# A change to a kernel

A Trainium2 kernel in Tile for eight cores. Each change is traced through the code before it is run; then its result is given, and at the end why.

## The inputs

From the reference program:

~~~python
kernel_name = 'mk_sandwich_d1_jaxref_r8_552990'
~~~

The reference program's inputs, by name, type and shape, before any split over the cores:

~~~text
L0_attn_values: bfloat16 [8, 256, 128]
L0_attn_input_weights: bfloat16 [128, 128]
L0_attn_output_weight: bfloat16 [128, 128]
L0_ffn_centroids: bfloat16 [8, 128]
L0_ffn_ln_g: bfloat16 [8, 128]
L0_ffn_ln_b: bfloat16 [8, 128]
L0_ffn_W1: bfloat16 [8, 128, 512]
L0_ffn_b1: bfloat16 [8, 512]
L0_ffn_W2: bfloat16 [8, 512, 128]
L0_ffn_b2: bfloat16 [8, 128]
~~~

## The kernel

This version passes the check below.

~~~python
import math
import numpy as np
from concourse import bass, mybir
from concourse.libnrt import (
    PhysicalAddress,
    get_dma_mask_from_physical,
    logical_to_physical_core_id,
)
F32 = mybir.dt.float32
F16 = mybir.dt.float16
I32 = mybir.dt.int32
BF16 = mybir.dt.bfloat16
I16 = mybir.dt.int16
AF = mybir.ActivationFunctionType
OP = mybir.AluOpType
AX = mybir.AxisListType
ET = mybir.EngineType
EPS = 1e-5
CORES = ("core_a", "core_b", "hbm")
def input_shard_spec():
    return {"L0_attn_values": (CORES, None, None)}
GAIN = 16.0
def _attn_table():
    stds = np.array([1.0, 2.0, 4.0, 8.0])
    p = np.arange(128)[:, None]
    tab = np.zeros((128, 4, 257), np.float64)
    for j, s in enumerate(stds):
        even = 2 * (p - np.arange(128)[None, :]) + s
        odd = 2 * (p - np.arange(129)[None, :]) + 1 + s
        dist = np.concatenate([even, odd], axis=1)
        tab[:, j, :] = GAIN * np.exp(-0.5 * (dist / s) ** 2) / (s * math.sqrt(2.0 * math.pi))
    return tab.astype(np.float16).reshape(128, 4 * 257)
def kernel(tc, ins, outs):
    nc = tc.nc
    out = outs[0]
    v, s, g, pe = nc.vector, nc.scalar, nc.gpsimd, nc.tensor
    tab_d = nc.inline_tensor(_attn_table(), "gauss")
    engines = {ET.PE, ET.Activation, ET.DVE, ET.Pool, ET.SP}
    with (
        tc.sbuf_pool(name="c", bufs=1) as C,
        tc.psum_pool(name="ps", bufs=1) as PS,
        tc.manual_schedule(engines=engines),
    ):
        def sb(name, shape, dt=F32):
            return C.tile(shape, dt, name=name)
        def ps(name, bank, shape, dt=F32):
            return PS.tile(shape, dt, name=name, tag=f"b{bank}")
        x = sb("x", [128, 2, 128], BF16)
        nc.sync.dma_start(
            out=x[:].rearrange("p t d -> p (t d)"),
            in_=ins["L0_attn_values"][0].rearrange("(p t) d -> p (t d)", t=2),
        )
        win = sb("win", [128, 128], BF16)
        s.dma_start(out=win[:], in_=ins["L0_attn_input_weights"][:, :])
        tab = sb("tab", [128, 4, 257], F16)
        nc.sync.dma_start(out=tab[:].rearrange("p j c -> p (j c)"), in_=tab_d[:, :])
        wout = sb("wout", [128, 128], BF16)
        nc.sync.dma_start(out=wout[:], in_=ins["L0_attn_output_weight"][:, :])
        ones = sb("ones", [128, 128], BF16)
        v.memset(ones[:], 1.0)
        eps_t = {}
        for i, val in enumerate((EPS, EPS * EPS)):
            eps_t[val] = sb(f"eps{i}", [128, 1])
            v.memset(eps_t[val][:], val)
        prm = sb("prm", [128, 4, 128], BF16)
        v.memset(prm[:], 0.0)
        b1 = sb("b1", [128, 512], BF16)
        v.memset(b1[:], 0.0)
        nc.sync.dma_start(out=prm[0:8, 1, :], in_=ins["L0_ffn_ln_g"][:, :])
        w1 = sb("w1", [128, 8, 512], BF16)
        w2 = sb("w2", [128, 8, 4, 128], BF16)
        w1d = ins["L0_ffn_W1"].rearrange("e d f -> d e f")
        w2d = ins["L0_ffn_W2"].rearrange("e (m c) d -> m e (c d)", c=4)
        for h in range(4):
            es = slice(2 * h, 2 * h + 2)
            nc.sync.dma_start(out=w1[:, es, :], in_=w1d[:, es, :])
        for h in range(4):
            es = slice(2 * h, 2 * h + 2)
            nc.sync.dma_start(out=w2[:, es].rearrange("m e c d -> m e (c d)"), in_=w2d[:, es, :])
        warm = sb("warm", [128, 1])
        s.activation(warm[:], ones[:, 0:1], AF.Abs_reciprocal_sqrt)
        ident = sb("ident", [128, 128], BF16)
        g.affine_select(ident[:], ones[:], [[-1, 128]], OP.is_equal, 0.0, base=0, channel_multiplier=1)
        ident16 = sb("ident16", [128, 128], F16)
        g.affine_select(ident16[:], ones[:], [[-1, 128]], OP.is_equal, 0.0, base=0, channel_multiplier=1)
        g.dma_start(out=prm[0:8, 0, :], in_=ins["L0_ffn_centroids"][:, :])
        g.dma_start(out=b1[0:8, :], in_=ins["L0_ffn_b1"][:, :])
        g.dma_start(out=prm[0:8, 2, :], in_=ins["L0_ffn_ln_b"][:, :])
        g.dma_start(out=prm[0:8, 3, :], in_=ins["L0_ffn_b2"][:, :])
        woutp = sb("woutp", [128, 128], BF16)
        g.tensor_copy(
            woutp[:].rearrange("o (j a e) -> o j a e", j=4, a=2),
            wout[:].rearrange("o (a j e) -> o j a e", a=2, j=4),
        )
        cmat = sb("cmat", [128, 128], BF16)
        g.tensor_scalar(cmat[:], ident[:], 1.0, -1.0 / 128, OP.mult, OP.add)
        tri = sb("tri", [128, 128], BF16)
        g.affine_select(tri[:], ones[:], [[1, 128]], OP.is_gt, 0.0, base=0, channel_multiplier=-1)
        base3 = sb("base3", [128, 2, 8], BF16)
        g.iota(base3[:], [[0, 2], [2, 8]], base=0, channel_multiplier=0, allow_small_or_imprecise_dtypes=True)
        first8 = sb("first8", [128, 2, 8])
        g.iota(first8[:], [[0, 2], [-1, 8]], base=8, channel_multiplier=0, allow_small_or_imprecise_dtypes=True)
        code = sb("code", [128, 512], I16)
        g.iota(code[:].rearrange("p (a b) -> p a b", a=8), [[256, 8], [1, 64]], base=0, channel_multiplier=0)
        sel = sb("sel", [128, 8, 64], BF16)
        g.tensor_copy(sel[:], ident[:, 0:8].unsqueeze(2).to_broadcast([128, 8, 64]))
        zj = ps("zj", 7, [128, 4, 128])
        def stats(src, name):
            st = sb(name, [128, 2, 3])
            v.bn_stats(st[:].rearrange("p a b -> p (a b)"), src)
            return st
        def rsqrt(st, name, mul=1.0, eps=EPS):
            r = sb(name, [128, 2])
            s.activation(r[:], st[:, :, 2], AF.Abs_reciprocal_sqrt, bias=eps_t[eps][:], scale=mul / 128)
            return r
        st1 = stats(x[:].rearrange("p t d -> p d t"), "st1")
        xm = sb("xm", [128, 2, 128], F16)
        for t in range(2):
            v.tensor_scalar(xm[:, t], x[:, t], st1[:, t, 1:2], 1.0 / GAIN, OP.subtract, OP.mult)
        r1 = rsqrt(st1, "r1")
        tpw = ps("tpw", 2, [128, 2, 128], BF16)
        pe.transpose(tpw[:, 0, :], win[:], ident[:])
        winT = sb("winT", [128, 128], BF16)
        s.activation(
            winT[:].rearrange("i (j a e) -> i j a e", j=4, a=2),
            tpw[:, 0, :].rearrange("i (a j e) -> i j a e", a=2, j=4),
            AF.Copy,
        )
        xnT = [sb(f"xnT{t}", [128, 128], F16) for t in range(2)]
        tpn = [ps(f"tpn{t}", t, [128, 128], F16) for t in range(2)]
        pe.transpose(tpn[0][:], xm[:, 0, :], ident16[:])
        pe.transpose(tpn[1][:], xm[:, 1, :], ident16[:])
        s.copy(xnT[0][:], tpn[0][:])
        v.tensor_copy(xnT[1][:], tpn[1][:])
        v_ps = [ps(f"v_ps{t}", 3 + t, [128, 128]) for t in range(2)]
        pe.matmul(v_ps[0][:], lhsT=xnT[0][:], rhs=winT[:], start=True, stop=True)
        cc_ps = ps("cc_ps", 1, [128, 5, 8])
        pe.matmul(cc_ps[:, 0, :], lhsT=prm[:, 0, :], rhs=ident[:, 0:8], start=True, stop=True)
        pe.matmul(v_ps[1][:], lhsT=xnT[1][:], rhs=winT[:], start=True, stop=True)
        cTr = sb("cTr", [128, 8], BF16)
        v.tensor_copy(cTr[:], cc_ps[:, 0, :])
        vh = [sb(f"vh{t}", [128, 128], F16) for t in range(2)]
        s.activation(vh[0][:], v_ps[0][:], AF.Copy, scale=r1[:, 0:1])
        v.tensor_scalar(vh[1][:], v_ps[1][:], r1[:, 1:2], None, OP.mult)
        pe.transpose(tpw[:, 1, :], woutp[:], ident[:])
        woutT = sb("woutT", [128, 128], BF16)
        s.copy(woutT[:], tpw[:, 1, :])
        pe.matmul(cc_ps[:, 1, :], lhsT=cmat[:], rhs=cTr[:], start=True, stop=True)
        cT = sb("cT", [128, 2, 8], BF16)
        v.tensor_copy(cT[:, 0, :], cc_ps[:, 1, :])
        v.tensor_tensor(cT[:, 1, :], cc_ps[:, 1, :], cT[:, 0, :], OP.subtract)
        at_ps = [ps(f"at_ps{t}", 5 + t, [128, 128]) for t in range(2)]
        def mix(kb):
            for j in range(4):
                for t in range(2):
                    off = 0 if t == kb else (129 if kb == 0 else 128)
                    pe.matmul(
                        at_ps[t][32 * j : 32 * j + 32, :],
                        lhsT=vh[kb][:, 32 * j : 32 * j + 32],
                        rhs=tab[:, j, off : off + 128],
                        start=kb == 0, stop=kb == 1, tile_position=(0, 32 * j), skip_group_check=True,
                    )
        mix(0)
        mix(1)
        ah = [sb(f"ah{t}", [128, 128], F16) for t in range(2)]
        v.tensor_copy(ah[0][:], at_ps[0][:])
        s.copy(ah[1][:], at_ps[1][:])
        w1v = w1[:].rearrange("d e (m c) -> d e c m", c=4)
        b1v = b1[:].rearrange("e (m c) -> e c m", c=4)
        h_ps, hps = {}, {}
        def onehot(e, n):
            return ident[:, e : e + 1].to_broadcast([128, n])
        def bias_b(pair):
            if pair < 3:
                hp = ps(f"h_ps{pair}", (3, 4, 2)[pair], [128, 4, 2, 64])
                h_ps[pair] = [hp[:, f] for f in range(4)]
                hps[pair] = hp
            else:
                hp = hps[3] = ps("h_ps3", 1, [128, 2, 2, 64])
                h_ps[pair] = [hp[:, 0], hp[:, 1]] + [zj[:, 2 + f].rearrange("p (i c) -> p i c", i=2) for f in range(2)]
            for f in range(4):
                pe.matmul(
                    h_ps[pair][f], lhsT=b1v[:, f, :],
                    rhs=ident[:, 2 * pair : 2 * pair + 2].unsqueeze(2).to_broadcast([128, 2, 64]),
                    start=f == 0 or (pair == 3 and f == 2), stop=False, skip_group_check=True,
                )
        def bias_l(pair):
            for i in range(2):
                e = 2 * pair + i
                for f in range(4):
                    pe.matmul(
                        h_ps[pair][f][:, i], lhsT=w1v[:, e, f, :], rhs=bTh[:, e : e + 1].to_broadcast([128, 64]),
                        start=False, stop=False, skip_group_check=True,
                    )
        for i in range(2):
            pe.matmul(cc_ps[:, 2, :], lhsT=woutp[:], rhs=cT[:, i, :], start=i == 0, stop=i == 1)
        wc = sb("wc", [128, 8], F16)
        v.tensor_copy(wc[:], cc_ps[:, 2, :])
        bias_b(0)
        a_ps = ps("a_ps", 0, [128, 2, 128])
        for t in range(2):
            pe.matmul(a_ps[:, t], lhsT=ah[t][:], rhs=woutT[:], start=True, stop=True)
        l1_ps = ps("l1_ps", 5, [128, 2, 8])
        for t in range(2):
            for i in range(2):
                pe.matmul(l1_ps[:, t, :], lhsT=xnT[t][:], rhs=cT[:, i, :], start=i == 0, stop=i == 1)
        l2_ps = ps("l2_ps", 6, [128, 2, 8])
        for t in range(2):
            pe.matmul(l2_ps[:, t, :], lhsT=ah[t][:], rhs=wc[:], start=True, stop=True)
        for i in range(2):
            pe.matmul(cc_ps[:, 3 + i, :], lhsT=prm[:, 1 + i, :], rhs=ident[:, 0:8], start=True, stop=True)
        l1 = sb("l1", [128, 2, 8])
        s.activation(l1[:], l1_ps[:], AF.Copy, scale=GAIN)
        l2 = sb("l2", [128, 2, 8])
        s.copy(l2[:], l2_ps[:])
        st2 = stats(a_ps[:].rearrange("p t d -> p d t"), "st2")
        bTh = sb("bTh", [128, 8], BF16)
        s.copy(bTh[:], cc_ps[:, 4, :])
        ra = rsqrt(st2, "ra")
        gbT = sb("gbT", [128, 2, 8])
        s.copy(gbT[:], cc_ps[:, 3:5, :])
        gT, bT = gbT[:, 0, :], gbT[:, 1, :]
        bias_b(1)
        bias_l(0)
        bb_ps = ps("bb_ps", 6, [128, 4, 128])
        for b in range(4):
            pe.matmul(bb_ps[:, b], lhsT=sel[:, 2 * b : 2 * b + 2, :], rhs=prm[:, 3, :], start=b == 0, stop=True, skip_group_check=True)
        b2b = sb("b2b", [128, 4, 128])
        s.copy(b2b[:], bb_ps[:])
        bias_l(1)
        lg = sb("lg", [128, 2, 8])
        g.tensor_tensor(lg[:], l2[:], ra[:].unsqueeze(2).to_broadcast([128, 2, 8]), OP.mult)
        g.tensor_tensor(lg[:], lg[:], l1[:], OP.add)
        x2p = sb("x2p", [128, 2, 128])
        for t in range(2):
            v.scalar_tensor_tensor(x2p[:, t], a_ps[:, t], ra[:, t : t + 1], x[:, t], OP.mult, OP.add)
        mx = sb("mx", [128, 2])
        v.tensor_reduce(mx[:], lg[:], AX.X, OP.max)
        ge = sb("ge", [128, 2, 8], BF16)
        v.tensor_tensor(ge[:], lg[:], mx[:].unsqueeze(2).to_broadcast([128, 2, 8]), OP.is_ge)
        rk_ps = ps("rk_ps", 5, [128, 2, 8])
        cnt_ps = zj[:, 0, 0:8]
        pe.matmul(rk_ps[:], lhsT=ones[:], rhs=base3[:], start=True, stop=False, skip_group_check=True)
        pe.matmul(rk_ps[:, 0:2, :], lhsT=tri[:], rhs=ge[:], start=False, stop=False, skip_group_check=True)
        pe.matmul(rk_ps[:, 1, :], lhsT=ones[:, 0:128], rhs=ge[:, 0, :], start=False, stop=True, skip_group_check=True)
        for t in range(2):
            pe.matmul(cnt_ps, lhsT=ones[:, 0:128], rhs=ge[:, t, :], start=t == 0, stop=t == 1)
        st3 = stats(x2p[:].rearrange("p t d -> p d t"), "st3")
        rx = rsqrt(st3, "rx", 1.0 + EPS, EPS * EPS)
        nm3 = sb("nm3", [128, 2])
        g.tensor_scalar(nm3[:], st3[:, :, 1], -1.0, 0.0, OP.mult, OP.add)
        tk = sb("tk", [128, 2, 128], BF16)
        xc = sb("xc", [128, 128])
        sl = sb("sl", [128, 2, 8])
        slot = sb("slot", [128, 2])
        v.tensor_tensor(sl[:], rk_ps[:], ge[:], OP.mult)
        v.tensor_scalar(xc[:], x2p[:, 0], st3[:, 0, 1:2], None, OP.subtract)
        v.tensor_reduce(slot[:], sl[:], AX.X, OP.add)
        s.activation(tk[:, 0], xc[:], AF.Copy, scale=rx[:, 0:1])
        g.tensor_scalar(tk[:, 1], x2p[:, 1], nm3[:, 1:2], rx[:, 1:2], OP.add, OP.mult)
        P = sb("P", [128, 2, 512], BF16)
        for t in range(2):
            v.tensor_scalar(P[:, t], code[:], slot[:, t : t + 1], None, OP.is_equal)
        rt = rsqrt(st3, "rt")
        fl = sb("fl", [128, 2])
        flag = sb("flag", [128, 1], I32)
        v.tensor_reduce(fl[:, 0:1], cnt_ps, AX.X, OP.max)
        v.tensor_reduce(fl[:, 1:2], cnt_ps, AX.X, OP.add)
        v.tensor_scalar(fl[:, 0:1], fl[:, 0:1], 64.0, None, OP.is_gt)
        v.scalar_tensor_tensor(flag[:], fl[:, 1:2], 256.0, fl[:, 0:1], OP.not_equal, OP.add)
        bias_b(2)
        bias_l(2)
        bias_b(3)
        bias_l(3)
        xs_ps = [ps(f"xs_ps{i}", 5 * i, [128, 4, 64]) for i in range(2)]
        for t in range(2):
            for i in range(2):
                pe.matmul(xs_ps[i][:].rearrange("p a b -> p (a b)"), lhsT=tk[:, t], rhs=P[:, t, 256 * i : 256 * i + 256], start=t == 0, stop=t == 1)
        xs = sb("xs", [128, 8, 64], BF16)
        for i in range(4):
            es, ls = slice(2 * i, 2 * i + 2), slice(2 * (i % 2), 2 * (i % 2) + 2)
            v.tensor_tensor(xs[:, es], xs_ps[i // 2][:, ls], gT[:, es].unsqueeze(2).to_broadcast([128, 2, 64]), OP.mult)
        S = [sb(f"S{t}", [128, 4, 128], BF16) for t in range(2)]
        S_ps = ps("S_ps", 6, [128, 2, 4, 128], BF16)
        for t in range(2):
            for b in range(4):
                pe.transpose(S_ps[:, t, b], P[:, t, 128 * b : 128 * b + 128], ident[:])
        s.copy(S[0][:], S_ps[:, 0])
        tr = sb("tr", [128, 2, 128], BF16)
        for t in range(2):
            g.tensor_scalar(tr[:, t], x2p[:, t], nm3[:, t : t + 1], rt[:, t : t + 1], OP.add, OP.mult)
        x2 = sb("x2", [128, 2, 128])
        mr = sb("mr", [128, 2])
        g.tensor_tensor(mr[:], st2[:, :, 1], ra[:], OP.mult)
        g.tensor_scalar(mr[:], mr[:], -1.0, 0.0, OP.mult, OP.add)
        for t in range(2):
            g.tensor_scalar(x2[:, t], x2p[:, t], mr[:, t : t + 1], 1.0, OP.add, OP.mult)
        h = sb("h", [128, 4, 4, 2, 64], BF16)
        y_ps = [ps(f"y_ps{i}", (0, 5, 3, 4)[i], [128, 128]) for i in range(4)]
        y = sb("y", [128, 4, 128], BF16)
        for e in range(8):
            for f in range(4):
                pe.matmul(h_ps[e // 2][f][:, e % 2], lhsT=w1v[:, e, f, :], rhs=xs[:, e, :], start=False, stop=True, skip_group_check=True)
        def h_src(b, lo, hi):
            if b < 3:
                return hps[b][:, lo:hi]
            return hps[3][:] if lo == 0 else zj[:, 2:4].rearrange("p f (i c) -> p f i c", i=2)
        def relu_act(b, lo=0, hi=4):
            s.activation(h[:, b, lo:hi], h_src(b, lo, hi), AF.Relu)
        def relu_dve(b, lo=0, hi=4):
            v.tensor_scalar(h[:, b, lo:hi], h_src(b, lo, hi), 0.0, None, OP.max)
        relu_act(0, 0, 2)
        relu_act(0, 2, 4)
        relu_dve(1)
        relu_act(2)
        relu_dve(3, 0, 2)
        relu_act(3, 2, 4)
        s.copy(S[1][:], S_ps[:, 1])
        for b in range(4):
            for f in range(4):
                for i in range(2):
                    e = 2 * b + i
                    pe.matmul(
                        y_ps[b][64 * i : 64 * i + 64, :], lhsT=h[:, b, f, i, :], rhs=w2[:, e, f, :],
                        start=f == 0, stop=f == 3, tile_position=(0, 64 * i), skip_group_check=True,
                    )
        for t in range(2):
            pe.matmul(zj[:, t], lhsT=ident[:], rhs=tr[:, t], start=t == 0, stop=False, skip_group_check=True)
        for b in range(4):
            v.tensor_tensor(y[:, b], y_ps[b][:], b2b[:, b], OP.add)
        z_ps = zj[:, 0:2]
        for b in range(4):
            for t in range(2):
                pe.matmul(z_ps[:, t], lhsT=S[t][:, b, :], rhs=y[:, b], start=False, stop=t == 1 and b == 3, skip_group_check=True)
        over = nc.values_load(flag[0:1, 0:1], engines=[ET.PE, ET.Activation, ET.DVE], min_val=0, max_val=2)
        with tc.If(over != 0):
            cand = sb("cand", [128, 2, 8])
            v.tensor_tensor(cand[:], ge[:], first8[:], OP.mult)
            top = sb("top", [128, 2])
            v.tensor_reduce(top[:], cand[:], AX.X, OP.max)
            one = sb("one", [128, 2, 8])
            v.tensor_tensor(one[:], cand[:], top[:].unsqueeze(2).to_broadcast([128, 2, 8]), OP.is_ge)
            xn_ps = ps("xnf_ps", 0, [128, 2, 128], BF16)
            for t in range(2):
                pe.transpose(xn_ps[:, t, :], tk[:, t, :], ident[:])
            xnf = sb("xnf", [128, 256], BF16)
            s.copy(xnf[:], xn_ps[:].rearrange("p t d -> p (t d)"))
            zf = sb("zf", [128, 2, 128])
            v.tensor_copy(zf[:], tr[:])
            for e in range(8):
                xg = sb(f"xg{e % 2}", [128, 256], BF16)
                s.activation(xg[:], xnf[:], AF.Identity, bias=bT[:, e : e + 1], scale=gT[:, e : e + 1])
                hf = sb(f"hf{e % 2}", [128, 4, 256], BF16)
                for k in range(2):
                    hf_ps = ps(f"hf_ps{e}{k}", 1 + k, [128, 2, 256])
                    for i in range(2):
                        f = 2 * k + i
                        pe.matmul(hf_ps[:, i], lhsT=b1v[:, f, :], rhs=onehot(e, 256), start=i == 0, stop=False, skip_group_check=True)
                        pe.matmul(hf_ps[:, i], lhsT=w1v[:, e, f, :], rhs=xg[:], start=False, stop=True, skip_group_check=True)
                    s.activation(hf[:, 2 * k : 2 * k + 2], hf_ps[:], AF.Relu)
                yf_ps = ps(f"yf_ps{e}", 3, [128, 2, 128])
                for t in range(2):
                    pe.matmul(yf_ps[:, t], lhsT=onehot(e, 128), rhs=prm[:, 3, :], start=t == 0, stop=False, skip_group_check=True)
                    for f in range(4):
                        pe.matmul(yf_ps[:, t], lhsT=hf[:, f, 128 * t : 128 * t + 128], rhs=w2[:, e, f, :], start=False, stop=f == 3, skip_group_check=True)
                for t in range(2):
                    v.scalar_tensor_tensor(zf[:, t], yf_ps[:, t], one[:, t, e : e + 1], zf[:, t], OP.mult, OP.add)
            v.tensor_copy(z_ps[:], zf[:])
        st4 = stats(z_ps[:].rearrange("p t d -> p d t"), "st4")
        rz = rsqrt(st4, "rz")
        u = sb("u", [128, 2, 128])
        res = sb("res", [128, 2, 128], BF16)
        for t in range(2):
            v.tensor_scalar(u[:, t], z_ps[:, t], st4[:, t, 1:2], None, OP.subtract)
        for t in range(2):
            v.scalar_tensor_tensor(res[:, t], u[:, t], rz[:, t : t + 1], x2[:, t], OP.mult, OP.add)
        recv = C.tile([128, 8, 256], BF16, name="recv")
        outv = out.rearrange("r (p t) d -> p r (t d)", t=2)
        s.dma_start(out=outv[:, 0], in_=res[:].rearrange("p t d -> p (t d)"))
        with tc.collective(replica_groups=[list(range(8))], shared_outs=[recv[:]], sems=1) as coll:
            (got,) = coll.sems
            for arm in tc.SwitchCoreId([ET.Pool, ET.SP], n=512):
                rank = arm.logical % 8
                root = logical_to_physical_core_id(arm.logical - rank, arm.node_id_4 & 1, trn_type="TRN2")
                if rank == 0:
                    inc = 0
                    for r in range(1, 8):
                        src = logical_to_physical_core_id(arm.logical + r, arm.node_id_4 & 1, trn_type="TRN2")
                        inc += bin(get_dma_mask_from_physical(src, arm.pa.phys)).count("1")
                    coll.wait_entry_barrier(synchronizes=[recv[:]])
                    coll.wait_inc(got, inc, acquire=[recv[:]])
                    nc.sync.dma_start(out=outv[:, 1:8], in_=recv[:, 1:8])
                else:
                    dst = PhysicalAddress.from_phys(root)
                    coll.remote_dma(
                        recv[:, rank], res[:].rearrange("p t d -> p (t d)"),
                        remote_sem=got, pid=dst.pnc, routing_id=dst.rid,
                        dma_engine_mask=get_dma_mask_from_physical(arm.pa.phys, root),
                    )
~~~

## The check

Each version is built for the chip and then run in the instruction-level simulator with its race detector on. The run must end, and the outputs must be finite and agree with the reference within bounds. A version can fail by a data race, a semaphore race, a deadlock, NaN or inf, wrong values, a read of memory that it has not written, or a refusal by the build. The simulator fills memory that was never written with NaN and refuses most reads of bytes that still belong to an earlier tile. Tile gives a tile its slot at its first write; tiles of one tag take their slots in the order in which the code first writes them, while other ready work may be reordered; a deadlock over slots is found when the kernel is built.

## Change 1, to the kernel above

~~~diff
--- before.py
+++ after.py
@@ -100,6 +100,9 @@
         g.iota(base3[:], [[0, 2], [2, 8]], base=0, channel_multiplier=0, allow_small_or_imprecise_dtypes=True)
         first8 = sb("first8", [128, 2, 8])
         g.iota(first8[:], [[0, 2], [-1, 8]], base=8, channel_multiplier=0, allow_small_or_imprecise_dtypes=True)
+        codeT = sb("codeT", [128, 4])
+        g.iota(codeT[0:64, :], [[512, 4]], base=0, channel_multiplier=1, allow_small_or_imprecise_dtypes=True)
+        g.iota(codeT[64:128, :], [[512, 4]], base=256, channel_multiplier=1, allow_small_or_imprecise_dtypes=True)
         code = sb("code", [128, 512], I16)
         g.iota(code[:].rearrange("p (a b) -> p a b", a=8), [[256, 8], [1, 64]], base=0, channel_multiplier=0)
         sel = sb("sel", [128, 8, 64], BF16)
@@ -239,10 +242,12 @@
         ge = sb("ge", [128, 2, 8], BF16)
         v.tensor_tensor(ge[:], lg[:], mx[:].unsqueeze(2).to_broadcast([128, 2, 8]), OP.is_ge)
         rk_ps = ps("rk_ps", 5, [128, 2, 8])
-        cnt_ps = zj[:, 0, 0:8]
         pe.matmul(rk_ps[:], lhsT=ones[:], rhs=base3[:], start=True, stop=False, skip_group_check=True)
         pe.matmul(rk_ps[:, 0:2, :], lhsT=tri[:], rhs=ge[:], start=False, stop=False, skip_group_check=True)
         pe.matmul(rk_ps[:, 1, :], lhsT=ones[:, 0:128], rhs=ge[:, 0, :], start=False, stop=True, skip_group_check=True)
+        bias_b(2)
+        row_ps = ps("row_ps", 6, [128, 264])
+        cnt_ps = row_ps[:, 256:264]
         for t in range(2):
             pe.matmul(cnt_ps, lhsT=ones[:, 0:128], rhs=ge[:, t, :], start=t == 0, stop=t == 1)
         st3 = stats(x2p[:].rearrange("p t d -> p d t"), "st3")
@@ -256,36 +261,38 @@
         v.tensor_tensor(sl[:], rk_ps[:], ge[:], OP.mult)
         v.tensor_scalar(xc[:], x2p[:, 0], st3[:, 0, 1:2], None, OP.subtract)
         v.tensor_reduce(slot[:], sl[:], AX.X, OP.add)
+        s16 = sb("s16", [128, 2], F16)
+        g.tensor_copy(s16[:], slot[:])
         s.activation(tk[:, 0], xc[:], AF.Copy, scale=rx[:, 0:1])
         g.tensor_scalar(tk[:, 1], x2p[:, 1], nm3[:, 1:2], rx[:, 1:2], OP.add, OP.mult)
         P = sb("P", [128, 2, 512], BF16)
         for t in range(2):
             v.tensor_scalar(P[:, t], code[:], slot[:, t : t + 1], None, OP.is_equal)
+        row = sb("row", [128, 264], F16)
+        s.copy(row[:], row_ps[:])
         rt = rsqrt(st3, "rt")
         fl = sb("fl", [128, 2])
         flag = sb("flag", [128, 1], I32)
-        v.tensor_reduce(fl[:, 0:1], cnt_ps, AX.X, OP.max)
-        v.tensor_reduce(fl[:, 1:2], cnt_ps, AX.X, OP.add)
+        v.tensor_reduce(fl[:, 0:1], row[:, 256:264], AX.X, OP.max)
+        v.tensor_reduce(fl[:, 1:2], row[:, 256:264], AX.X, OP.add)
         v.tensor_scalar(fl[:, 0:1], fl[:, 0:1], 64.0, None, OP.is_gt)
         v.scalar_tensor_tensor(flag[:], fl[:, 1:2], 256.0, fl[:, 0:1], OP.not_equal, OP.add)
-        bias_b(2)
         bias_l(2)
+        for t in range(2):
+            pe.matmul(row_ps[:, 128 * t : 128 * t + 128], lhsT=s16[:, t : t + 1].to_broadcast([128, 128]), rhs=ident16[:], start=False, stop=True, skip_group_check=True)
         bias_b(3)
-        bias_l(3)
         xs_ps = [ps(f"xs_ps{i}", 5 * i, [128, 4, 64]) for i in range(2)]
         for t in range(2):
             for i in range(2):
                 pe.matmul(xs_ps[i][:].rearrange("p a b -> p (a b)"), lhsT=tk[:, t], rhs=P[:, t, 256 * i : 256 * i + 256], start=t == 0, stop=t == 1)
+        bias_l(3)
         xs = sb("xs", [128, 8, 64], BF16)
         for i in range(4):
             es, ls = slice(2 * i, 2 * i + 2), slice(2 * (i % 2), 2 * (i % 2) + 2)
             v.tensor_tensor(xs[:, es], xs_ps[i // 2][:, ls], gT[:, es].unsqueeze(2).to_broadcast([128, 2, 64]), OP.mult)
-        S = [sb(f"S{t}", [128, 4, 128], BF16) for t in range(2)]
-        S_ps = ps("S_ps", 6, [128, 2, 4, 128], BF16)
-        for t in range(2):
-            for b in range(4):
-                pe.transpose(S_ps[:, t, b], P[:, t, 128 * b : 128 * b + 128], ident[:])
-        s.copy(S[0][:], S_ps[:, 0])
+        S = sb("S", [128, 4, 256], BF16)
+        for b in range(4):
+            g.tensor_scalar(S[:, b], row[:, 0:256], codeT[:, b : b + 1], None, OP.is_equal)
         tr = sb("tr", [128, 2, 128], BF16)
         for t in range(2):
             g.tensor_scalar(tr[:, t], x2p[:, t], nm3[:, t : t + 1], rt[:, t : t + 1], OP.add, OP.mult)
@@ -309,13 +316,11 @@
             s.activation(h[:, b, lo:hi], h_src(b, lo, hi), AF.Relu)
         def relu_dve(b, lo=0, hi=4):
             v.tensor_scalar(h[:, b, lo:hi], h_src(b, lo, hi), 0.0, None, OP.max)
-        relu_act(0, 0, 2)
-        relu_act(0, 2, 4)
+        relu_act(0)
         relu_dve(1)
         relu_act(2)
         relu_dve(3, 0, 2)
         relu_act(3, 2, 4)
-        s.copy(S[1][:], S_ps[:, 1])
         for b in range(4):
             for f in range(4):
                 for i in range(2):
@@ -331,7 +336,7 @@
         z_ps = zj[:, 0:2]
         for b in range(4):
             for t in range(2):
-                pe.matmul(z_ps[:, t], lhsT=S[t][:, b, :], rhs=y[:, b], start=False, stop=t == 1 and b == 3, skip_group_check=True)
+                pe.matmul(z_ps[:, t], lhsT=S[:, b, 128 * t : 128 * t + 128], rhs=y[:, b], start=False, stop=t == 1 and b == 3, skip_group_check=True)
         over = nc.values_load(flag[0:1, 0:1], engines=[ET.PE, ET.Activation, ET.DVE], min_val=0, max_val=2)
         with tc.If(over != 0):
             cand = sb("cand", [128, 2, 8])
~~~

### Trace

1. The diff, in its order.
 - Hunk 1: new fp32 SBUF tile `codeT` [128, 4], filled by two Pool iotas on partitions 0-63 and 64-127.
 - Hunk 2: `cnt_ps` leaves `zj[:, 0, 0:8]` (bank 7). `bias_b(2)` moves up to here. A new tile `row_ps` [128, 264] fp32 under tag `b6` appears, with `cnt_ps = row_ps[:, 256:264]`.
 - Hunk 3: `s16` (fp16 copy of `slot`, Pool); `row` [128, 264] fp16, filled by `s.copy(row[:], row_ps[:])`; the two count reductions read `row[:, 256:264]`; two PE matmuls into `row_ps[:, 0:256]`; `bias_l(3)` moves behind the `xs_ps` matmuls; `S_ps` (tag `b6`), its transposes and the copy to `S[0]` go; `S` becomes one tile [128, 4, 256], made on Pool by `is_equal`.
 - Hunk 4: the two half calls of `relu_act(0, ...)` become one; the copy to `S[1]` goes.
 - Hunk 5: the z matmuls take `S[:, b, 128 * t : 128 * t + 128]`.

2. `codeT`. With the channel multiplier counted from the first partition of the operand, partition p below 64 gets 512b + p, and partition p from 64 gets 512b + 256 + (p - 64). Slots use 256 per expert: `base3` holds 2e, summed by `ones` over 128 partitions to 256e, plus the rank. Block b covers experts 2b and 2b+1, so row 0 of b = 0 is code 0, row 64 is code 256, and row 127 of b = 3 is 1536 + 256 + 63 = 1855. `code` numbers its 512 columns the same way, so the layouts agree. Both iotas write all 128 partitions before `S` reads them. Closed.

3. Moved `bias_b(2)`. It first writes `h_ps2`, tag `b2`, bank 2. The earlier tile of that tag is `tpw`, last read by `s.copy(woutT[:], tpw[:, 1, :])`, far earlier in code. The operands `b1v` and `ident` were written long before. Its f = 0 matmul has `start=True` and clears bank 2 only; f = 1 to 3 find clear bits and overwrite. `bias_l(2)` later adds where those bits are set. Closed.

4. Tag `b6`. In code order its tiles are `at_ps1`, `l2_ps`, `bb_ps`, then `row_ps`, with `bufs=1`. The first write of `row_ps` is the count matmul, which must wait for the release of `bb_ps`, whose only reader is `s.copy(b2b[:], bb_ps[:])`. That copy stands earlier on Activation and waits only for the `bb_ps` matmuls, earlier on PE. No cycle is visible. Closed.

5. Count matmuls, t = 0 and 1: output `row_ps[:, 256:264]`, with `start` on t = 0. The Trainium skill's PSUM page states that such a start clears the written bits, not the data, over the whole 2 KiB bank on the quadrants written. M = 128, so all four quadrants are covered. Afterwards only columns 256-263 carry set bits; columns 0-255 have clear bits and have received no write as part of `row_ps`. The bytes there are the leavings of `bb_ps` [128, 4, 128], which filled all 512 columns.

6. Do the later row matmuls compute the right thing? They are `pe.matmul(row_ps[:, 128 * t : 128 * t + 128], lhsT=s16[:, t : t + 1].to_broadcast([128, 128]), rhs=ident16[:], start=False, ...)`. Output [m, n] is the sum over k of s16[k, t] * ident16[k, n], that is s16[n, t] on each row. Bits are clear in columns 0-255, so they overwrite. fp16 holds integers to 2048 exactly and the greatest valid code is 1855. Both operands are fp16. The arithmetic is sound.

7. Does `row` see that result? The order in the changed text is the question. Hunk 3 reads, from top to bottom: the `P` loop; `row = sb("row", ...)`; `s.copy(row[:], row_ps[:])`; `rt`; the four flag operations; `bias_l(2)`; and only then the two matmuls into `row_ps[:, 0:256]`. The copy thus precedes both writes in code. No other line writes columns 0-255 of `row_ps`: the only writers are the count matmuls (256-263) and these two.

8. Could scheduling put the matmuls first? Dependencies are recorded as instructions are traced. When the copy is traced, the sole writers known are the count matmuls, so it waits for those. When the row matmuls are traced, the copy is already a reader of the same bytes, so they become a write after a read and must wait for the copy. Moreover, the kernel lists all engines in `tc.manual_schedule(engines=engines)`. No order allows the copy to see the row matmuls' output. Nothing is unordered here, so this is not a race.

9. What the copy meets, trip by trip: columns 256-263 hold counts; columns 0-255 on every partition were never written under `row_ps` and held `bb_ps` data before. The full `row_ps[:]` slice includes them. The check refuses most reads of bytes that still belong to an earlier tile. If that refusal were absent, `row[:, 0:256]` would carry the `b2` biases, `S` would compare them with codes, and z would be wrong; the refusal comes earlier.

10. Pool and the new operands. `s16` reads SBUF `slot`; `S` reads SBUF `row` and `codeT`, so Pool has no PSUM operand. `S` and `y` are both bf16 in the z matmuls. In shape, `S[:, b, 128t : 128t + 128]` is [slot, token], which contracts over slots with `y[:, b]` [slot, d]. Counts up to 256 pass fp16 exactly. Closed.

11. Bank 7 after the move. `zj` now gets its first write in `bias_b(3)`, f = 2, with `start=True`; f = 3 overwrites on clear bits. The later `tr` matmul at t = 0 starts again and clears bits, after the hidden accumulation in columns 256-511 has finished on PE in code order; data there stays. Closed.

12. `bias_l(3)` behind the `xs_ps` matmuls still precedes the expert matmuls that accumulate into `h_ps[3]`; its `start=False` adds to bits set by `bias_b(3)`. The merged `relu_act(0)` covers `hps[0][:, 0:4]`, the same bytes. No later reader of `S_ps` or `S[t][...]` in the old form is left. Closed.

13. Weighing. The one fault is in step 7: `s.copy(row[:], row_ps[:])` reads 256 columns per partition before their only writers are issued, on every schedule, and the dependency makes the writers wait for it. It is met at that copy, before `S`, z or the result are formed. Wrong values would be the outcome only if the read were let through; a deadlock has no cycle to rest on. The forecast is a refused read of bytes that `row_ps` never received.

Verdict before the run: it reads memory that it has not written, or goes out of bounds (chance of passing: 3 in 100).

### Result

The version read memory that it had not written, or went out of bounds.

~~~text
concourse.bass_interp.WorkerFailure: Worker process crashed during simulation: 1 (exit code 1), 2 (exit code 1), 3 (exit code 1), 4 (exit code 1), 5 (exit code 1), 6 (exit code 1), 7 (exit code 1), 8 (exit code 1)
Worker 1 raised RuntimeError: Attempt to read data for psum tensor row_ps_300 (id: 18) accessed memory that's potentially conflicting with
- bb_ps_266 (line 47, id: 15)
(The other workers' errors are in this exception's `raised`, and on stderr.)
~~~

## Trying a fix

Step 7 found it: `s.copy(row[:], row_ps[:])` reads columns 0-255 before their two writers. Worker 1's message names that read, of `row_ps_300`, over bytes left by `bb_ps_266`. Moving the writers up, rather than the copy down, also keeps `row` written before the count reductions.

~~~diff
--- before.py
+++ after.py
@@ -269,4 +269,6 @@
         for t in range(2):
             v.tensor_scalar(P[:, t], code[:], slot[:, t : t + 1], None, OP.is_equal)
+        for t in range(2):
+            pe.matmul(row_ps[:, 128 * t : 128 * t + 128], lhsT=s16[:, t : t + 1].to_broadcast([128, 128]), rhs=ident16[:], start=False, stop=True, skip_group_check=True)
         row = sb("row", [128, 264], F16)
         s.copy(row[:], row_ps[:])
@@ -279,6 +281,4 @@
         v.scalar_tensor_tensor(flag[:], fl[:, 1:2], 256.0, fl[:, 0:1], OP.not_equal, OP.add)
         bias_l(2)
-        for t in range(2):
-            pe.matmul(row_ps[:, 128 * t : 128 * t + 128], lhsT=s16[:, t : t + 1].to_broadcast([128, 128]), rhs=ident16[:], start=False, stop=True, skip_group_check=True)
         bias_b(3)
         xs_ps = [ps(f"xs_ps{i}", 5 * i, [128, 4, 64]) for i in range(2)]
~~~

All 264 columns of `row_ps` are now written before the copy. The count start left bits clear in columns 0-255, so the row matmuls overwrite. PE waits for `s16`, which needs only `rk_ps` and `ge`, both from earlier work, so no cycle arises. What remains is a fault hidden behind the first, chiefly in the `codeT` iota from partition 64 or the Pool comparison; both look sound, so a pass is likely. Chance of passing: 88 in 100.

The patched version passed the check.

The pass confirms that the copy now reads 264 written columns, and it bears out the `codeT` iota and the Pool comparison in the simulator; the patched version was not run on a chip. The patch cures the fault and keeps the change. It also puts `bias_l(2)` behind the row matmuls on PE. Moving the copy and the four flag operations below the matmuls would also mend it.

## Why change 1 failed

The deciding rule is the check's own, printed with it: most reads of bytes that still belong to an earlier tile are refused, this copy's among them. Before the change every column was written above its reader: the transposes filled `S_ps` before its copies, and the reductions read `cnt_ps` alone.

On a chip the fault is real, though not run: `row[:, 0:256]` would hold old PSUM contents, the output biases if nothing else wrote there. `S` would compare those with `codeT`, and z would be wrong wherever the `over` branch does not replace it. The Trainium skill's PSUM page says a `first_mm` matmul clears bits and not data, so the old bytes stay readable.

The trace in hindsight. The cause was reached: step 7 decided it by listing the writers of `row_ps` against the place of the copy, and step 9 named `bb_ps` as the earlier owner. Recounted: columns 0-255 and 256-263 make 264; `bb_ps` has 4 x 128 = 512 columns; the greatest code is 1536 + 256 + 63 = 1855, exact in fp16. Step 7's "the only writers" holds against the code.

Step 11 holds against the code: `zj` gets its first write in `bias_b(3)`, f = 2, with `start=True`, f = 3 overwrites on clear bits, and the `tr` matmul at t = 0 comes on PE after the expert matmuls into columns 256-511. The pass of the patched version bears out steps 4, 6 and 10 to 12 in the simulator, as a whole and not each alone.

To carry over. When a copy out of PSUM takes a whole tile that several matmuls fill in parts, check that each column range has its writer above the copy in the code, above all when a new tile reuses a tag.
